# A change to a kernel

A Trainium2 kernel in raw Bass. Each change is traced through the code before it is run; then its result is given, and at the end why.

## The inputs

From the reference program:

~~~python
kernel_name = 'mk_prb_d1_jaxref_r8_0dc7c0'
_drawn_inputs = setup_inputs
def setup_inputs(seed: int=0):
    np.random.seed(seed)
    _w = jnp.asarray
    def _L0_attn_setup():
        import jax, jax.numpy as jnp
        import numpy as np
        HEADS = 16
        DIM_HEAD = 64
        RMS_EPS = 1e-12
        key = jax.random.key(seed)
        k1, k2, k3 = jax.random.split(key, 3)
        b, n, dim = (2, 256, 128)
        dim_inner = HEADS * DIM_HEAD
        x = jax.random.normal(k1, (b, n, dim), dtype=jnp.float32)
        gamma = jnp.ones((dim,), dtype=jnp.float32)
        w_qkv = jax.random.normal(k2, (dim, 3 * dim_inner), dtype=jnp.float32) * dim ** (-0.5)
        w_out = jax.random.normal(k3, (dim_inner, dim), dtype=jnp.float32) * dim_inner ** (-0.5)
        return {'x': x, 'gamma': gamma, 'w_qkv': w_qkv, 'w_out': w_out}
    _L0_attn_in = _L0_attn_setup()
    def _L0_ffn_setup():
        import jax, jax.numpy as jnp
        import numpy as np
        B, S, D, F, E = (2, 256, 128, 512, 8)
        LN_EPS = 1e-05
        def _layer_norm(x, gamma, beta):
            mu = jnp.mean(x, axis=-1, keepdims=True)
            var = jnp.mean(jnp.square(x - mu), axis=-1, keepdims=True)
            return (x - mu) * jax.lax.rsqrt(var + LN_EPS) * gamma + beta
        key = jax.random.key(seed)
        ks = jax.random.split(key, 8)
        def xavier(k, shape):
            fan_in, fan_out = (shape[-1], shape[-2])
            a = jnp.sqrt(6.0 / (fan_in + fan_out))
            return jax.random.uniform(k, shape, jnp.float32, -a, a)
        return {'tgt': jax.random.normal(ks[0], (B, S, D), jnp.float32), 'Wr': xavier(ks[1], (E, D)), 'br': jnp.zeros((E,), jnp.float32), 'W1': xavier(ks[2], (E, F, D)), 'b1': jnp.zeros((E, F), jnp.float32), 'W2': xavier(ks[3], (E, D, F)), 'b2': jnp.zeros((E, D), jnp.float32), 'gamma': jnp.ones((D,), jnp.float32), 'beta': jnp.zeros((D,), jnp.float32)}
    _L0_ffn_in = _L0_ffn_setup()
    _d = {'L0_attn_x': _L0_attn_in['x'], 'L0_attn_gamma': _L0_attn_in['gamma'], 'L0_attn_w_qkv': _L0_attn_in['w_qkv'], 'L0_attn_w_out': _L0_attn_in['w_out'], 'L0_ffn_Wr': _L0_ffn_in['Wr'], 'L0_ffn_br': _L0_ffn_in['br'], 'L0_ffn_W1': _L0_ffn_in['W1'], 'L0_ffn_b1': _L0_ffn_in['b1'], 'L0_ffn_W2': _L0_ffn_in['W2'], 'L0_ffn_b2': _L0_ffn_in['b2'], 'L0_ffn_gamma': _L0_ffn_in['gamma'], 'L0_ffn_beta': _L0_ffn_in['beta']}
    _x0 = _d['L0_attn_x']
    _d['L0_attn_x'] = jax.random.normal(jax.random.fold_in(jax.random.key(seed), 1), (4, 1024, 128), dtype=_x0.dtype)
    del _x0
    return _d
def setup_inputs(seed=0):
    import zlib
    import numpy as np
    out = dict(_drawn_inputs(seed))
    spreads = {'L0_attn_gamma': (1.0, 0.2),
     'L0_ffn_br': (0.0, 0.1),
     'L0_ffn_b1': (0.0, 0.1),
     'L0_ffn_b2': (0.0, 0.1),
     'L0_ffn_gamma': (1.0, 0.2),
     'L0_ffn_beta': (0.0, 0.1)}
    factors = {}
    for name, (base, spread) in spreads.items():
        noise = np.random.default_rng([zlib.crc32(name.encode()), seed]).standard_normal(out[name].shape)
        drawn = base * np.exp(spread * noise) if base else spread * noise
        out[name] = jnp.asarray(drawn.astype(out[name].dtype))
    for name, factor in factors.items():
        out[name] = (out[name] * factor).astype(out[name].dtype)
    return out
~~~

## The kernel

This version passes the check below. Parts that the changes do not touch are left out, as marked.

~~~python
from contextlib import ExitStack
import concourse.bass as bass
from concourse import mybir
# ... lines 4 to 9 stand in the diff
I32 = mybir.dt.int32
U32 = mybir.dt.uint32
P = 128
BANK = 512
LN_EPS = 1e-5
RMS_EPS = 1e-12
TINY = 1e-30
MASKED = -1e30
def attention_and_experts(nc, x, attn_gamma, w_qkv, w_out, w_router, b_router,
                          w1, b1, w2, b2, ffn_gamma, ffn_beta, out):
    BATCH, SEQ, D = x.shape
    EXPERTS, FF, _ = w1.shape
    HEAD = 64
    HEADS = w_out.shape[0] // HEAD
    PAIRS = HEADS // 2
    TILES = SEQ // P
    ALL_TILES = BATCH * TILES
    GROUP = BANK // P
    FT = FF // P
    SCALE = float(HEAD) ** -0.5
# ... lines 30 to 32 left out
    with ExitStack() as whole:
        def sb(ctx, name, shape, dt=F32):
            return ctx.enter_context(nc.sbuf_tensor(name, shape, dt))
        def ps(ctx, name, shape, dt=F32):
            return ctx.enter_context(nc.psum_tensor(name, shape, dt))
        def sem(name):
            return whole.enter_context(nc.semaphore(name))
# ... lines 40 to 43 left out
        ident = sb(whole, "ident", [P, P])
# ... lines 45 to 51 left out
        RT = ALL_TILES // REGIONS
        REGION = 2 * RT + EXPERTS - 1
        SORTED = REGIONS * REGION
        sorted_x = nc.dram_tensor("sorted_x", [SORTED * P, D], F32).ap()
# ... lines 56 to 87 left out
        waited = sem("waited")
# ... lines 89 to 99 left out
        def qkv_weights(sp, hp):
            src = w_qkv.rearrange("d (s h c) -> d s h c", s=3, c=P)
            sp.dma_start(w_raw[:], src[:, :, bass.ds(hp, 1)].rearrange("d s h c -> d (s h) c")
                         ).then_inc(qkv_loaded, 16)
        with ExitStack() as ph1:
            LOAD = 3
# ... lines 106 to 124 left out
            before = sb(ph1, "before", [P, EXPERTS, EXPERTS])
# ... lines 126 to 149 left out
            base = sb(ph1, "base", [P, EXPERTS])
            ends = sb(ph1, "ends", [P, EXPERTS])
            small = sb(ph1, "small", [P, EXPERTS, EXPERTS])
            slot = sb(ph1, "slot", [P, RT, EXPERTS])
# ... lines 154 to 158 left out
            rows = w2_raw[:, 0:2].rearrange("p a b -> p (a b)")[:, 0:2 * LOAD * D].rearrange(
# ... lines 160 to 163 left out
            bank = [ps(ph1, f"bank{i}", [P, BANK]) for i in range(4)]
# ... lines 165 to 212 left out
            with nc.Block() as block:
                @block.sync
                def _(sp):
                    for b in range(BATCH):
                        sp.dma_start(acc[:, b * TILES:(b + 1) * TILES],
                                     x_tiles[:, b * TILES:(b + 1) * TILES]).then_inc(x_loaded[b], 16)
                    qkv_weights(sp, 0)
                    sp.wait_ge(set_up, 1)
                    flat = sorted_x.rearrange("(p a) d -> p (a d)", p=P)
                    width = SORTED * P // 13
                    for i in range(13):
                        sp.dma_start(flat[:, i * width:(i + 1) * width], zeros[:]).then_inc(zeroed, 16)
                    src = sorted_x.rearrange("(j p) d -> p j d", p=P)
                    def load(m, slot):
                        sp.wait_ge(rows_turned, m * LOAD + 1)
                        sp.dma_start(rows[:, slot], src[:, bass.ds(m * LOAD, LOAD)]).then_inc(rows_loaded[slot], 16)
                    sp.wait_ge(turned, units.index(("w2", 1)) + 1)
                    loads = REGION // LOAD
                    for r in range(REGIONS):
                        sp.wait_ge(scattered[r], 16 * 2 * RT)
# ... lines 233 to 243 left out
                def _(pool):
# ... lines 245 to 253 left out
                    pool.affine_select(out=ident[:], in_=ident[:], pattern=[[1, P]], compare_op=ALU.is_equal,
                                       fill=0.0, base=0, channel_multiplier=-1).then_inc(set_up, 1)
                    pool.affine_select(out=earlier[:], in_=earlier[:], pattern=[[1, P]], compare_op=ALU.is_gt,
                                       fill=0.0, base=0, channel_multiplier=-1).then_inc(set_up, 1)
                    pool.affine_select(out=before[:], in_=before[:], pattern=[[1, EXPERTS], [-1, EXPERTS]],
                                       compare_op=ALU.is_gt, fill=0.0, base=0,
                                       channel_multiplier=0).then_inc(set_up, 1)
# ... lines 261 to 270 left out
                def _(act):
# ... lines 272 to 277 left out
                    half = EXPERTS * FT // 2
                    for i in range(2):
                        act.dma_start(w1_raw[:, i * half:(i + 1) * half],
                                      w1_src[:, i * half:(i + 1) * half]).then_inc(w1_loaded[i], 16)
                    act.dma_start(w2_raw[:], w2.rearrange("e d f -> d e f")).then_inc(w2_loaded, 16)
                    act.dma_start(b2_all[:], b2.partition_broadcast(P)).then_inc(b2_loaded, 16)
                    def normed(b):
                        act.wait_ge(xn_ready, b + 1)
                        if b >= 2:
                            act.wait_ge(turned, units.index(("n", (b - 1) * per_batch - 1)) + 1)
                        for t in range(TILES):
                            ins = act.activation(nrm[:, b % 2, t], xn[:, b * TILES + t], ACT.Copy,
                                                 scale=nscale[:, b * TILES + t:b * TILES + t + 1])
                        ins.then_inc(nrm_ready, 1)
                    def evacuate(u):
                        kind, n = units[u]
                        src = bank[u % 4]
                        act.wait_ge(turned, u + 1)
                        cols = slice(n * BANK, (n + 1) * BANK)
                        if kind == "w1":
                            act.activation(w1T_hi[:, n], src[:], ACT.Copy).then_inc(act_read, 1)
                        elif kind == "n":
                            act.activation(nT[:, cols], src[:], ACT.Copy, scale=agamma[:, 0:1])
                            act.activation(nT_hi[:, cols], src[:], ACT.Copy,
                                           scale=agamma[:, 0:1]).then_inc(act_read, 1)
                        elif kind == "wr":
                            act.activation(wrT[:], src[:, 0:EXPERTS], ACT.Copy).then_inc(bank_free[u % 4], 1)
                        elif kind == "xn":
                            if n >= 2:
                                act.wait_ge(logits_done, n - 1)
                            act.activation(xnT[:, n % 2], src[:], ACT.Copy).then_inc(bank_free[u % 4], 1)
                        elif kind == "w2":
                            act.activation(w2T[:, n].rearrange("p f d -> p (f d)"), src[:],
                                           ACT.Copy).then_inc(bank_free[u % 4], 1)
                        elif kind == "b1":
                            act.activation(b1T[:], src[:, 0:EXPERTS * FT], ACT.Copy).then_inc(bank_free[u % 4], 1)
# ... lines 314 to 348 left out
                    def rows_to_hi(j, k):
                        act.wait_ge(rows_turned, j + 1 + (LOAD + 1))
                        act.activation(rowsT_hi[:, k % 2], turned_rows[k % 2], ACT.Copy).then_inc(rows_hi, 1)
                    act.wait_ge(set_up, 7)
                    act.sem_inc(waited, 1)
# ... lines 354 to 357 left out
                def _(dve):
# ... lines 359 to 363 left out
                    dve.sem_inc(rows_turned, LOAD + 1)
                    dve.sem_inc(expert_copied, 4)
                    for n in range(RESULTS):
                        dve.sem_inc(expert_stored[n], 16)
# ... lines 368 to 394 left out
                    def lower(u):
                        kind, n = units[u]
                        src = bank[u % 4]
# ... lines 398 to 400 left out
                        if kind == "w1":
                            dve.tensor_tensor(w1T_lo[:, n], src[:], w1T_hi[:, n].bitcast(F32),
                                              ALU.subtract).then_inc(bank_free[u % 4], 1)
                        else:
                            cols = slice(n * BANK, (n + 1) * BANK)
                            dve.scalar_tensor_tensor(out=nT_lo[:, cols], in0=src[:], scalar=agamma[:, 0:1],
                                                     in1=nT_hi[:, cols].bitcast(F32), op0=ALU.mult,
                                                     op1=ALU.subtract).then_inc(bank_free[u % 4], 1)
                    def router(r):
                        over = [P, RT, EXPERTS]
                        shape4 = [P, RT, EXPERTS, EXPERTS]
                        dve.wait_ge(logits_done, (r + 1) * RT // GROUP)
# ... lines 413 to 428 left out
                        dve.tensor_tensor(gap[:], two[:, 1], two[:, 0], ALU.subtract).then_inc(exp_asked, 1)
# ... lines 430 to 484 left out
                    dve.sem_inc(set_up, 1)
# ... lines 486 to 488 left out
                    def rows_to_lo(j, k):
                        dve.wait_ge(rows_hi, j + 1)
                        dve.tensor_tensor(rowsT_lo[:, k % 2], turned_rows[k % 2], rowsT_hi[:, k % 2].bitcast(F32),
                                          ALU.subtract).then_inc(rows_split, 1)
                    def step(j, k, i):
# ... lines 494 to 499 left out
                        if has(j, i, 0):
                            dve.wait_ge(hidden_done, j + 1)
                            dve.tensor_copy(hidden[:, k % 2], bank[k % 2][:]).then_inc(hidden_copied, 1)
                        if has(j, i, -2):
                            dve.wait_ge(expert_stored[(k - 2) % RESULTS], times(k - 2, i, RESULTS) * 16 + 16)
                            dve.wait_ge(expert_out, j - 1)
                            dve.tensor_tensor(result[:, (k - 2) % RESULTS], obank[k % 2][:],
                                              b2_all[:, bass.ds(e, 1)].rearrange("p e d -> p (e d)"),
                                              ALU.add).then_inc(expert_copied, 1)
                    expert_steps(dve, step)
                @block.tensor
                def _(pe):
                    def turn(u):
# ... lines 513 to 515 left out
                        dst = bank[u % 4]
# ... lines 517 to 532 left out
                        else:
                            b = n // per_batch
                            pe.wait_ge(xn_ready if kind == "xn" else nrm_ready, b + 1)
                            for q in range(GROUP):
                                t = n * GROUP + q
                                src = xn[:, t] if kind == "xn" else nrm[:, b % 2, t % TILES]
# ... lines 539 to 578 left out
                    pe.sem_inc(waited, 1)
                    tile_experts = {}
                    def turn_rows(j, k, i):
                        slot = k // LOAD % 2
                        if k % LOAD == 0:
                            pe.wait_ge(rows_loaded[slot], times(k, i, 2 * LOAD) * 16 + 16)
                        pe.transpose(turned_rows[k % 2], rows[:, slot, k % LOAD], ident[:]).then_inc(rows_turned, 1)
# ... lines 586 to 618 left out
                    expert_steps(pe, step)
        wout_loaded = sem("wout_loaded")
        wqk_hi_done = sem("wqk_hi_done")
        wqk_split = sem("wqk_split")
        mask_zeroed = sem("mask_zeroed")
# ... lines 624 to 643 stand in the diff
        y_added = sem("y_added")
        stored = sem("stored")
        small2_loaded = sem("small2_loaded")
        group_taken = sem("group_taken")
        gathered = sem("gathered")
        x_again = sem("x_again")
        comb_step = sem("comb_step")
# ... lines 651 to 658 stand in the diff
            probs = sb(ph2, "probs", [P, RING, BANK])
            p_hi = sb(ph2, "p_hi", [P, RING, BANK], F32R)
            p_lo = sb(ph2, "p_lo", [P, RING, BANK], F32R)
            heads = sb(ph2, "heads", [HEAD + 1, 2, SEQ])
# ... lines 663 to 672 stand in the diff
            places = sb(ph2, "places", [P, 2 * GROUP], U32)
            two_y = sb(ph2, "two_y", [P, 2 * GROUP, D])
            x_row = sb(ph2, "x_row", [P, GROUP, D])
            gstat = sb(ph2, "gstat", [P, GROUP, 6])
            gmom = sb(ph2, "gmom", [P, GROUP, 2])
            gvar = sb(ph2, "gvar", [P, 3, GROUP])
            gsc = sb(ph2, "gsc", [P, 4, GROUP])
            max_ps = ps(ph2, "max_ps", [P, 2, BANK])
            score_ps = [ps(ph2, f"score_ps{i}", [P, BANK]) for i in range(2)]
            head_ps = ps(ph2, "head_ps", [P, SEQ])
            misc_ps = [ps(ph2, f"misc_ps{i}", [P, BANK]) for i in range(2)]
            chunks = [(half, j, max(half * BANK, j * P))
                      for half, keys in ((0, (0, 3, 1, 2)), (1, (0, 7, 1, 6, 2, 5, 4, 3))) for j in keys]
            LAST = [3, 11]
# ... lines 687 to 700 stand in the diff
            COMBINE_STEPS = 11 + RSQRT_STEPS
            Y_AT = [6, 9, 10]
            y_units = [(0, 3), (3, 3), (6, 2)]
            CUT = 11
            MISC_KINDS = ("project", "shift", "y")
            TAKEN_LATER = {"project_lo": "project", "add": "y"}
            def beside(g, c, last):
                order, at = [], g * CH + c
# ... lines 709 to 735 stand in the diff
                if (g, c) in COMBINE_AT:
                    order.append(("combine", COMBINE_AT.index((g, c)), 0))
                if g == G - 3 and c == 10 and not last:
                    order.append(("weights", 0, 0))
                if at >= LAG:
                    order.append(("pv", (at - LAG) // CH, (at - LAG) % CH))
                return order
            def numbered(order, n):
                out_, place = [], {}
                for o in order:
                    if o[0] in MISC_KINDS:
                        place[o] = n
                        out_.append((*o, n))
                        n += 1
                    elif o[0] in TAKEN_LATER:
                        out_.append((*o, place[(TAKEN_LATER[o[0]], *o[1:])]))
                    else:
                        out_.append((*o, None))
                return out_
# ... lines 755 to 762 stand in the diff
            first_units = misc_units(before_loop)
            MISC0 = len(first_units)
            def plan(last):
                order = []
                for at in range(CUT, G * CH + (LAG if last else CUT)):
                    order += beside(at // CH, at % CH, last)
                if last:
                    order += [(kind, G - 1, n) for n in range(len(y_units)) for kind in ("y", "add")]
                return numbered(order, MISC0)
# ... lines 772 to 786 stand in the diff
                return hp * (G * 2) + (g * 2 + half)
            def n_y(hp, g, n):
                return hp * (G * len(y_units)) + (g * len(y_units) + n)
            def n_batch(hp, p):
# ... lines 791 to 796 left out
            with nc.Block() as block:
                @block.sync
                def _(sp):
                    def out_weights(hp):
                        src = w_out.rearrange("(h s c) d -> c h s d", s=2, c=HEAD)
                        sp.dma_start(wo[0:HEAD, :, 0:D], src[:, bass.ds(hp, 1)].rearrange("c h s d -> c (h s) d")
                                     ).then_inc(wout_loaded, 16)
                    def copies(hp, p):
                        i = p % 2
                        sp.wait_ge(hi_done, n_batch(hp, p) * 8 + 8)
                        for s in range(2):
                            k_hi, q_hi = k_a[i][s][0:HEAD, :].bitcast(F32), q_a[i][s][0:HEAD, :].bitcast(F32)
                            sp.dma_start(k_a[i][s][HEAD:P, :].bitcast(F32), k_hi).then_inc(copies_done, 16)
# ... lines 810 to 819 stand in the diff
                                sp.wait_ge(group_taken, hp + 1)
                                sp.dma_start(x_row[:], x_tiles[:, bass.ds(hp * GROUP, GROUP)]).then_inc(x_again, 16)
                            if o[0] == "project" and o[1] == BATCH - 1 and o[2] == 5 and not last:
                                sp.wait_ge(misc_ready, n_misc(hp, o[3]) + 1)
                                qkv_weights(sp, hp + 1)
                            if o[0] == "y" and o[1:3] == (G - 1, len(y_units) - 1) and not last:
                                sp.wait_ge(misc_ready, n_misc(hp, o[3]) + 1)
                                out_weights(hp + 1)
                        if last:
                            sp.wait_ge(comb_step, PAIRS * COMBINE_STEPS)
                            for p in range(BATCH):
                                sp.wait_ge(y_added, n_y(hp, 2 * p + 1, len(y_units) - 1) + 3)
                                sp.dma_start(out_tiles[:, p * TILES:(p + 1) * TILES],
                                             acc[:, p * TILES:(p + 1) * TILES]).then_inc(stored, 16)
                            sp.wait_ge(stored, 16 * BATCH)
                    run(walk, sp)
# ... lines 836 to 857 stand in the diff
                                n = o[1] - 1
                                pool.wait_ge(group_taken, hp + 1)
                                pool.sem_inc(waited, 1)
                                pool.indirect_dma_start(
                                    two_y[:, n], None, sorted_y,
                                    bass.IndirectOffsetOnAxis(ap=places[:, n:n + 1], axis=0)).then_inc(gathered, 16)
                            if o[0] != "score":
                                continue
# ... lines 866 to 886 stand in the diff
                    act.sem_inc(probs_ready, 2)
                    act.sem_inc(heads_out[0], 1)
                    act.sem_inc(heads_out[1], 1)
                    def w_hi(hp):
                        act.wait_ge(qkv_loaded, hp * 16 + 16)
                        act.activation(wqk_hi[:], w_raw[:, 0:2], ACT.Copy).then_inc(wqk_hi_done, 1)
                    def project(hp, p, n, u):
                        i = p % 2
                        act.wait_ge(misc_ready, n_misc(hp, u) + 1)
                        src = misc_ps[u % 2]
                        if n < 4:
                            dst, cols = (q_a, k_a)[n // 2][i], slice(n % 2 * BANK, (n % 2 + 1) * BANK)
                            for s in range(2):
                                act.activation(dst[s][0:HEAD, cols], src[s * HEAD:(s + 1) * HEAD, :],
                                               ACT.Copy).then_inc(hi_done, 1)
                        else:
                            t = (n - 4) * GROUP
                            act.activation(v_hi[i][:, t:t + GROUP, :, 0:HEAD],
                                           src[:].rearrange("p (t s c) -> p t s c", s=2, c=HEAD),
# ... lines 906 to 914 stand in the diff
                            kind, g, c, u = o
                            if kind == "score":
                                half, j, q0 = chunks[c]
                                width = (half + 1) * BANK - q0
                                act.wait_ge(scores_ready, n_chunk(hp, g, c) + 1)
                                act.wait_ge(pv_done, n_chunk(hp, g, c) + 1)
                                for p in (probs, p_hi):
                                    ins = act.activation(p[:, (g * CH + c) % RING, 0:width],
                                                         score_ps[(g * CH + c) % 2][:, 0:width], ACT.Exp,
                                                         scale=SCALE)
# ... lines 925 to 931 left out
                            elif kind == "pv" and c in LAST:
                                half = LAST.index(c)
                                cols = slice(half * BANK, (half + 1) * BANK)
                                act.wait_ge(pv_done, n_chunk(hp, g, c) + 1 + RING)
                                act.activation(heads[:, g % 2, cols], head_ps[0:HEAD + 1, cols],
                                               ACT.Copy).then_inc(heads_out[half], 1)
                    run(walk, act)
                @block.vector
                def _(dve):
                    def w_lo(hp):
                        dve.wait_ge(wqk_hi_done, hp + 1)
                        dve.tensor_tensor(wqk_lo[:], w_raw[:, 0:2], wqk_hi[:].bitcast(F32),
                                          ALU.subtract).then_inc(wqk_split, 1)
                    def project(hp, p, n, u):
                        i = p % 2
                        if n >= 4:
                            t = (n - 4) * GROUP
                            dve.wait_ge(v_hi_done, n_batch(hp, p) * 2 + (n - 3))
                            dve.tensor_tensor(v_lo[i][:, t:t + GROUP],
                                              misc_ps[u % 2][:].rearrange("p (t s c) -> p t s c", s=2, c=HEAD),
                                              v_hi[i][:, t:t + GROUP, :, 0:HEAD].bitcast(F32),
                                              ALU.subtract).then_inc(v_done, 1)
                            return
                        cols = slice(n % 2 * BANK, (n % 2 + 1) * BANK)
                        src = misc_ps[u % 2]
                        for s in range(2):
                            dve.wait_ge(hi_done, n_batch(hp, p) * 8 + (n * 2 + s + 1))
                            hi = (q_a, k_a)[n // 2][i][s][0:HEAD, cols].bitcast(F32)
                            lo = q_a[i][s][HEAD:P, cols] if n < 2 else k_b[i][s][0:HEAD, cols]
# ... lines 961 to 991 stand in the diff
                            dve.wait_ge(small2_loaded, 32)
                            dve.wait_ge(x_again, hp * 16 + 16)
                            dve.tensor_copy(gsc[:, 0], mean[:, toks])
                            dve.tensor_copy(gsc[:, 1], rstd[:, toks])
# ... lines 996 to 1002 left out
                        elif part in (2, 3):
                            if part == 2:
                                dve.wait_ge(gathered, hp * (16 * 2 * GROUP) + 16 * 2 * GROUP)
# ... lines 1006 to 1012 left out
                        elif part == 5:
                            dve.sem_inc(waited, 1)
# ... lines 1015 to 1027 left out
                        else:
                            dve.tensor_tensor(x_row[:], x_row[:], fbeta[:].unsqueeze(1).broadcast_to(over),
                                              ALU.add).then_inc(comb_step, 1)
# ... lines 1031 to 1033 left out
                    def denominators(hp, g, n, u):
                        t0, tiles = y_units[n]
                        src = misc_ps[u % 2][:, 0:tiles * (D + 1)].rearrange("p (t d) -> p t d", t=tiles)
                        dve.wait_ge(misc_ready, n_misc(hp, u) + 1)
                        dve.reciprocal(rden[:, u % 2, 0:tiles], src[:, :, D]).then_inc(recip_done, 1)
                    def add_y(hp, g, n, u):
                        t0, tiles = y_units[n]
                        src = misc_ps[u % 2][:, 0:tiles * (D + 1)].rearrange("p (t d) -> p t d", t=tiles)
                        dve.wait_ge(recip_done, n_y(hp, g, n) + 1)
                        for t in range(tiles):
                            row = acc[:, g // 2 * TILES + t0 + t]
# ... lines 1045 to 1047 left out
                    dve.sem_inc(pv_done, RING)
                    dve.sem_inc(y_added, 2)
                    w_lo(0)
                    def walk(hp, order, last):
                        for o in order:
# ... lines 1053 to 1055 left out
                            elif kind == "project_lo":
                                project(hp, g, c, u)
                            elif kind == "weights":
                                w_lo(hp + 1)
                            elif kind == "y":
# ... lines 1061 to 1082 stand in the diff
                    def misc_read(hp, kind, g, n):
                        if kind == "project" and n < 4:
                            pe.wait_ge(lo_done, n_batch(hp, g) * 4 + (n + 1))
# ... lines 1086 to 1092 stand in the diff
                        if u >= 2:
                            misc_read(hp, *units[u - 2])
                        if 0 <= u - MISC0 < 2:
                            kind, g, n = misc_units(plan(False))[u - MISC0 - 2]
                            misc_read(hp, kind, g - (BATCH if kind == "project" else G), n)
                        return misc_ps[u % 2]
                    def project(hp, p, n, u):
                        toks = (p % BATCH) * SEQ
                        dst = misc_bank(hp, u)
                        if n < 4:
# ... lines 1103 to 1108 left out
                            ins = pe.matmul(dst[:], wqk_lo[:, w], nT_hi[:, cols], start=False, stop=True)
                        else:
                            for q in range(GROUP):
                                t0 = toks + ((n - 4) * GROUP + q) * P
                                ins = pe.matmul(dst[:, q * P:(q + 1) * P], nT[:, t0:t0 + P], w_raw[:, 2],
                                                start=True, stop=True)
# ... lines 1115 to 1136 stand in the diff
                        dst = score_ps[(g * CH + c) % 2][:, 0:(half + 1) * BANK - q0]
# ... lines 1138 to 1157 stand in the diff
                            pe.wait_ge(v_done, n_batch(hp, g // 2) * 2 + 2)
                        slot, cols = (g * CH + c) % RING, slice(q0, (half + 1) * BANK)
                        pe.matmul(head_ps[0:HEAD + 1, cols], v_hi[i][:, j, s], p_hi[:, slot, 0:width],
                                  start=(j == 0), stop=False)
                        pe.matmul(head_ps[0:HEAD, cols], v_lo[i][:, j, s], p_hi[:, slot, 0:width],
# ... lines 1163 to 1165 left out
                    def project_out(hp, g, n, u):
                        t0, tiles = y_units[n]
                        dst = misc_bank(hp, u)
                        if n == 0:
                            pe.wait_ge(heads_out[0], hp * G + (g + 2))
                            pe.wait_ge(heads_out[1], hp * G + (g + 2))
                            if g == 0:
                                pe.wait_ge(wout_loaded, hp * 16 + 16)
                        for t in range(tiles):
                            q0 = (t0 + t) * P
                            ins = pe.matmul(dst[:, t * (D + 1):(t + 1) * (D + 1)], heads[:, g % 2, q0:q0 + P],
                                            wo[:, g % 2], start=True, stop=True)
                        ins.then_inc(misc_ready, 1)
# ... lines 1179 to 1198 left out
def kernel(**inputs):
# ... lines 1200 to 1205 left out
    for name in _INS:
        a = _np.ascontiguousarray(inputs[name])
        arrays[f"in_{name}_dram"] = a
        args.append(nc.dram_tensor(f"in_{name}_dram", a.shape, _mybir.dt.from_np(a.dtype), kind="ExternalInput").ap())
    for i, (shape, dtype) in enumerate(_OUTS):
        dt = _mybir.dt.from_np(_np.dtype(dtype))
        args.append(nc.dram_tensor(f"out_{i}_dram", shape, dt, kind="ExternalOutput").ap())
# ... lines 1213 to 1216 left out
~~~

## The check

Each version is built for the chip and then run in the instruction-level simulator with its race detector on. The run must end, and the outputs must be finite and agree with the reference within bounds. A version can fail by a data race, a semaphore race, a deadlock, NaN or inf, wrong values, a read of memory that it has not written, or a refusal by the build. The simulator fills memory that was never written with NaN and refuses most reads of bytes that still belong to an earlier tile.

## Change 1, to the kernel above

~~~diff
--- before.py
+++ after.py
@@ -4,6 +4,7 @@
 ALU = mybir.AluOpType
 ACT = mybir.ActivationFunctionType
 AX_X = mybir.AxisListType.X
+AX_XY = mybir.AxisListType.XY
 F32 = mybir.dt.float32
 F32R = mybir.dt.float32r
 BF16 = mybir.dt.bfloat16
@@ -624,20 +625,17 @@
         attn_consts = sem("attn_consts")
         max_scores = sem("max_scores")
         max_taken = sem("max_taken")
-        max_split = sem("max_split")
-        max_step = sem("max_step")
         misc_ready = sem("misc_ready")
         hi_done = sem("hi_done")
         lo_done = sem("lo_done")
         v_hi_done = sem("v_hi_done")
         v_done = sem("v_done")
-        pool_split = sem("pool_split")
-        dve_split = sem("dve_split")
+        p_split = sem("p_split")
         copies_done = sem("copies_done")
-        shift_done = sem("shift_done")
+        shift_turned = sem("shift_turned")
+        shift_done = [sem(f"shift_done{i}") for i in range(2)]
         scores_ready = sem("scores_ready")
         probs_ready = sem("probs_ready")
-        diag_masked = sem("diag_masked")
         pv_done = sem("pv_done")
         heads_out = [sem(f"heads_out{i}") for i in range(2)]
         recip_done = sem("recip_done")
@@ -651,8 +649,8 @@
         with ExitStack() as ph2:
             q_a = [[sb(ph2, f"q_a{i}{s}", [P, SEQ], F32R) for s in range(2)] for i in range(2)]
             k_a = [[sb(ph2, f"k_a{i}{s}", [P, SEQ], F32R) for s in range(2)] for i in range(2)]
-            q_b = [[sb(ph2, f"q_b{i}{s}", [HEAD + 2, SEQ], F32R) for s in range(2)] for i in range(2)]
-            k_b = [[sb(ph2, f"k_b{i}{s}", [HEAD + 2, SEQ], F32R) for s in range(2)] for i in range(2)]
+            q_b = [[sb(ph2, f"q_b{i}{s}", [HEAD + 1, SEQ], F32R) for s in range(2)] for i in range(2)]
+            k_b = [[sb(ph2, f"k_b{i}{s}", [HEAD + 1, SEQ], F32R) for s in range(2)] for i in range(2)]
             v_hi = [sb(ph2, f"v_hi{i}", [P, TILES, 2, HEAD + 1], F32R) for i in range(2)]
             v_lo = [sb(ph2, f"v_lo{i}", [P, TILES, 2, HEAD], F32R) for i in range(2)]
             RING = 6
@@ -663,10 +661,10 @@
             wqk_hi = sb(ph2, "wqk_hi", [P, 2, P], F32R)
             wqk_lo = sb(ph2, "wqk_lo", [P, 2, P], F32R)
             wo = sb(ph2, "wo", [HEAD + 1, 2, D + 1])
-            mask = sb(ph2, "mask", [P, SEQ])
-            unread = sb(ph2, "unread", [P, 2, BANK], BF16)
+            ident16 = sb(ph2, "ident16", [P, P], BF16)
+            later = sb(ph2, "later", [P, P], BF16)
             row_max = sb(ph2, "row_max", [P, 2, TILES])
-            shift = sb(ph2, "shift", [P, 2, TILES, 2], F32R)
+            shift = sb(ph2, "shift", [GROUP, 2, P], F32R)
             rden = sb(ph2, "rden", [P, 2, 4])
             fgamma = sb(ph2, "fgamma", [P, D])
             fbeta = sb(ph2, "fbeta", [P, D])
@@ -687,14 +685,15 @@
             CH = len(chunks)
             DIAG = [q0 == j * P for _, j, q0 in chunks]
             WIDTH = [(half + 1) * BANK - q0 for half, _, q0 in chunks]
-            BY_DVE = [DIAG[c] and WIDTH[c] > 2 * P for c in range(CH)]
             LAG = 4
-            SPLIT_LAG = 2
+            CONSTS = 7
             G = BATCH * 2
-            max_parts = [(0, 0), (1, 0), (2, 0), (3, 0), (4, 0), (5, 0), (4, BANK), (6, 0), (5, BANK), (7, 0),
-                         (6, BANK), (7, BANK)]
-            MAX_AT = list(range(CH))
-            assert len(max_parts) == CH and CH % 2 == 0
+            max_parts = [(0, 0), (1, 1), (2, 0), (3, 1), (7, None), (6, None), (5, None), (4, None)]
+            MAX_AT = [0, 1, 2, 3, 4, 6, 8, 10]
+            PARTS = len(max_parts)
+            BEFORE = [-1, -1, 0, 1, 3, 4, 5, 6]
+            HALF_MAX = [3, PARTS - 1]
+            assert CH % 2 == 0
             PROJECT_AT = [{0: 0, 1: 1, 3: 2, 5: 3}, {1: 4, 5: 5}]
             GATHER_AT = [(1, c) for c in (6, 7, 8, 9, 10, 11)] + [(2, c) for c in (1, 3, 5)]
             COMBINE_AT = [(g, c) for g in (3, 4, 5) for c in (0, 2, 3, 6, 7, 10, 11)][:10 + RSQRT_STEPS]
@@ -709,27 +708,17 @@
                 final = G if last else 2 * G
                 if g < final:
                     order.append(("score", g, c))
-                if g < final and c == 1:
-                    order.append(("max_lo", g, 1))
                 if g + 1 < final and c in MAX_AT:
                     order.append(("max", g + 1, MAX_AT.index(c)))
-                if at >= SPLIT_LAG and (at - SPLIT_LAG) // CH < final:
-                    order.append(("low", (at - SPLIT_LAG) // CH, (at - SPLIT_LAG) % CH))
-                if g < final and c == 0:
-                    order.append(("max_hi", g, 1))
-                if g + 1 < final and c == 4:
-                    order.append(("max_hi", g + 1, 0))
-                if g + 1 < final and c == 5:
-                    order.append(("max_lo", g + 1, 0))
                 if c in PROJECT_AT[g % 2] and (g // 2 + 1) * 2 < final:
                     order.append(("project", g // 2 + 1, PROJECT_AT[g % 2][c]))
                     order.append(("project_lo", *order[-1][1:]))
                 if g and g < final and c in Y_AT:
                     order.append(("y", g - 1, Y_AT.index(c)))
                     order.append(("add", g - 1, Y_AT.index(c)))
-                if g + 1 < final and c == 8:
+                if g + 1 < final and c == 7:
                     order.append(("shift", g + 1, 0))
-                if g < final and c == 2:
+                if g < final and c == 1:
                     order.append(("shift", g, 1))
                 if (g, c) in GATHER_AT:
                     order.append(("gather", GATHER_AT.index((g, c)), 0))
@@ -755,8 +744,8 @@
             def misc_units(order):
                 return [o[:3] for o in order if o[0] in MISC_KINDS]
             before_loop = ([(kind, 0, n) for n in range(6) for kind in ("project", "project_lo")]
-                           + [("max", 0, m) for m in range(len(max_parts))]
-                           + [("max_hi", 0, 0), ("max_lo", 0, 0), ("shift", 0, 0)])
+                           + [("max", 0, m) for m in range(PARTS)]
+                           + [("shift", 0, 0)])
             for c in range(CUT):
                 before_loop += beside(0, c, False)
             before_loop = numbered(before_loop, 0)
@@ -772,15 +761,9 @@
             MISC = len(misc_units(plan(False)))
             assert MISC % 2 == 0
             def n_max(hp, g, m):
-                return hp * (G * len(max_parts)) + (g * len(max_parts) + m)
+                return hp * (G * PARTS) + (g * PARTS + m)
             def n_chunk(hp, g, c):
                 return hp * (G * CH) + (g * CH + c)
-            def n_diag(hp, g, c):
-                return hp * (G * sum(DIAG)) + (g * sum(DIAG) + sum(DIAG[:c]))
-            def n_dve(hp, g, c):
-                return hp * (G * sum(BY_DVE)) + (g * sum(BY_DVE) + sum(BY_DVE[:c]))
-            def n_pool(hp, g, c):
-                return hp * (G * (CH - sum(BY_DVE))) + (g * (CH - sum(BY_DVE)) + c - sum(BY_DVE[:c]))
             def n_misc(hp, u):
                 return hp * MISC + u
             def n_half(hp, g, half):
@@ -810,10 +793,17 @@
                             sp.dma_start(q_b[i][s][0:HEAD, :].bitcast(F32), q_hi).then_inc(copies_done, 16)
                     sp.dma_start(fgamma[:], ffn_gamma.partition_broadcast(P)).then_inc(small2_loaded, 16)
                     sp.dma_start(fbeta[:], ffn_beta.partition_broadcast(P)).then_inc(small2_loaded, 16)
-                    sp.wait_ge(attn_consts, 2)
+                    sp.wait_ge(attn_consts, 1)
                     out_weights(0)
+                    def lay_shift(hp, g, half):
+                        sp.wait_ge(shift_turned, n_half(hp, g, half) + 1)
+                        row = q_b[g // 2 % 2][g % 2][HEAD:HEAD + 1, half * BANK:(half + 1) * BANK]
+                        sp.dma_start(row.bitcast(F32).rearrange("o (t p) -> o t p", p=P),
+                                     shift[:, half].bitcast(F32)).then_inc(shift_done[half], 16)
                     def walk(hp, order, last):
                         for o in order:
+                            if o[0] == "shift":
+                                lay_shift(hp, o[1], o[2])
                             if o[0] == "project" and o[2] == 3:
                                 copies(hp, o[1])
                             if o[0] == "gather" and o[1] == 0:
@@ -836,22 +826,22 @@
                 @block.gpsimd
                 def _(pool):
                     pool.memset(wo[:], 0.0).then_inc(mask_zeroed, 1)
-                    pool.memset(mask[:], 0.0).then_inc(mask_zeroed, 1)
                     for i in range(2):
                         pool.memset(v_hi[i][:, :, :, HEAD:HEAD + 1].bitcast(F32), 1.0).then_inc(mask_zeroed, 1)
+                    pool.memset(later[:], 0.0).then_inc(mask_zeroed, 1)
                     pool.wait_ge(mask_zeroed, 4)
-                    tri = mask[:, SEQ - P:SEQ]
-                    pool.affine_select(out=tri, in_=tri, pattern=[[-1, P]], compare_op=ALU.is_ge, fill=MASKED,
-                                       base=0, channel_multiplier=1).then_inc(attn_consts, 1)
-                    pool.wait_ge(attn_consts, 1)
                     pool.memset(wo[HEAD:HEAD + 1, :, D:D + 1], 1.0).then_inc(attn_consts, 1)
-                    n = 2
+                    n = 1
                     for i in range(2):
                         for s in range(2):
                             pool.wait_ge(attn_consts, n)
-                            pool.memset(k_b[i][s][HEAD:HEAD + 2, :].bitcast(F32), 1.0).then_inc(attn_consts, 1)
+                            pool.memset(k_b[i][s][HEAD:HEAD + 1, :].bitcast(F32), 1.0).then_inc(attn_consts, 1)
                             n += 1
                     pool.wait_ge(attn_consts, n)
+                    pool.tensor_copy(ident16[:], ident[:]).then_inc(attn_consts, 1)
+                    pool.affine_select(out=later[:], in_=later[:], pattern=[[1, P]], compare_op=ALU.is_ge,
+                                       fill=MASKED, base=0, channel_multiplier=-1).then_inc(attn_consts, 1)
+                    pool.wait_ge(attn_consts, CONSTS)
                     def walk(hp, order, last):
                         for o in order:
                             if o[0] == "gather" and o[1]:
@@ -866,21 +856,10 @@
                             _, g, c, _ = o
                             slot = (g * CH + c) % RING
                             pool.wait_ge(probs_ready, n_chunk(hp, g, c) + 1 + 2)
-                            if DIAG[c]:
-                                pool.sem_inc(waited, 1)
-                                for tile in (probs[:, slot, 0:P], p_hi[:, slot, 0:P].bitcast(F32)):
-                                    out_tile = p_hi[:, slot, 0:P] if tile.tensor.name == "p_hi" else tile
-                                    ins = pool.affine_select(out=out_tile, in_=tile, pattern=[[1, P]],
-                                                             compare_op=ALU.is_ge, fill=0.0, base=0,
-                                                             channel_multiplier=-1)
-                                ins.then_inc(diag_masked, 1)
-                            if not BY_DVE[c]:
-                                if DIAG[c]:
-                                    pool.wait_ge(diag_masked, n_diag(hp, g, c) + 1)
-                                w = WIDTH[c]
-                                pool.tensor_tensor(p_lo[:, slot, 0:w], probs[:, slot, 0:w],
-                                                   p_hi[:, slot, 0:w].bitcast(F32),
-                                                   ALU.subtract).then_inc(pool_split, 1)
+                            w = WIDTH[c]
+                            pool.tensor_tensor(p_lo[:, slot, 0:w], probs[:, slot, 0:w],
+                                               p_hi[:, slot, 0:w].bitcast(F32),
+                                               ALU.subtract).then_inc(p_split, 1)
                     run(walk, pool)
                 @block.scalar
                 def _(act):
@@ -906,9 +885,8 @@
                                            ACT.Copy).then_inc(v_hi_done, 1)
                     def shifts(hp, g, half, u):
                         act.wait_ge(misc_ready, n_misc(hp, u) + 1)
-                        dst = q_b[g // 2 % 2][g % 2]
-                        act.activation(dst[HEAD:HEAD + 2, half * BANK:(half + 1) * BANK], misc_ps[u % 2][0:2, :],
-                                       ACT.Copy).then_inc(shift_done, 1)
+                        act.activation(shift[:, half], misc_ps[u % 2][0:GROUP, 0:P], ACT.Copy,
+                                       scale=-1.0).then_inc(shift_turned, 1)
                     w_hi(0)
                     def walk(hp, order, last):
                         for o in order:
@@ -961,31 +939,13 @@
                             ins = dve.tensor_tensor(lo, src[s * HEAD:(s + 1) * HEAD, :], hi, ALU.subtract)
                         ins.then_inc(lo_done, 1)
                     def maximum(hp, g, m):
-                        t, k0 = max_parts[m]
-                        width = min((t + 1) * P - k0, BANK)
-                        end = SEQ if (t + 1) * P <= k0 + BANK else SEQ - P
-                        if g == 0 and m == 0:
-                            dve.wait_ge(attn_consts, 1)
+                        t, bank = max_parts[m]
                         dve.wait_ge(max_scores, n_max(hp, g, m) + 1)
-                        if g or m >= 2:
-                            dve.wait_ge(max_taken, n_max(hp, g, m) - 1)
-                        dve.sem_inc(waited, 1)
-                        so_far = row_max[:, g % 2, t:t + 1]
-                        dve.tensor_tensor_reduce(out=unread[:, m % 2, 0:width], in0=max_ps[:, m % 2, 0:width],
-                                                 in1=mask[:, end - width:end], scale=1.0,
-                                                 scalar=so_far if k0 else MASKED, op0=ALU.add, op1=ALU.max,
-                                                 accum_out=so_far).then_inc(max_taken, 1)
-                    def max_hi(hp, g, half):
-                        rows = slice(half * GROUP, (half + 1) * GROUP)
-                        dve.wait_ge(max_taken, n_max(hp, g, max_parts.index((3, 0) if half == 0 else (7, BANK))) + 1)
-                        dve.tensor_scalar(shift[:, g % 2, rows, 0], row_max[:, g % 2, rows], -1.0, None,
-                                          ALU.mult).then_inc(max_step, 1)
-                    def max_lo(hp, g, half):
-                        rows = slice(half * GROUP, (half + 1) * GROUP)
-                        dve.wait_ge(max_step, n_half(hp, g, half) + 1)
-                        dve.scalar_tensor_tensor(out=shift[:, g % 2, rows, 1], in0=row_max[:, g % 2, rows],
-                                                 scalar=-1.0, in1=shift[:, g % 2, rows, 0].bitcast(F32),
-                                                 op0=ALU.mult, op1=ALU.subtract).then_inc(max_split, 1)
+                        if bank is None:
+                            src, axes = max_ps[:, :, 0:(t + 1) * P // 2], AX_XY
+                        else:
+                            src, axes = max_ps[:, bank, 0:(t + 1) * P], AX_X
+                        dve.tensor_reduce(row_max[:, g % 2, t:t + 1], src, axes, ALU.max).then_inc(max_taken, 1)
                     def combine(hp, part):
                         toks, over = bass.ds(hp * GROUP, GROUP), [P, GROUP, D]
                         if part == 0:
@@ -1061,22 +1021,11 @@
                                 denominators(hp, g, c, u)
                             elif kind == "add":
                                 add_y(hp, g, c, u)
-                            elif kind == "max_hi":
-                                max_hi(hp, g, c)
-                            elif kind == "max_lo":
-                                max_lo(hp, g, c)
                             elif kind == "gather" and g == 0:
                                 dve.tensor_copy(places[:].rearrange("p (n q) -> p n q", n=2),
                                                 slots[:, :, bass.ds(hp * GROUP, GROUP)]).then_inc(group_taken, 1)
                             elif kind == "combine":
                                 combine(hp, g)
-                            elif kind == "low" and BY_DVE[c]:
-                                half, j, q0 = chunks[c]
-                                slot, width = (g * CH + c) % RING, (half + 1) * BANK - q0
-                                dve.wait_ge(diag_masked, n_diag(hp, g, c) + 1)
-                                dve.tensor_tensor(p_lo[:, slot, 0:width], probs[:, slot, 0:width],
-                                                  p_hi[:, slot, 0:width].bitcast(F32),
-                                                  ALU.subtract).then_inc(dve_split, 1)
                     run(walk, dve)
                 @block.tensor
                 def _(pe):
@@ -1086,7 +1035,7 @@
                         elif kind == "project":
                             pe.wait_ge(v_done, n_batch(hp, g) * 2 + (n - 3))
                         elif kind == "shift":
-                            pe.wait_ge(shift_done, n_half(hp, g, n) + 1)
+                            pe.wait_ge(shift_turned, n_half(hp, g, n) + 1)
                         else:
                             pe.wait_ge(y_added, n_y(hp, g, n) + 3)
                     def misc_bank(hp, u):
@@ -1115,22 +1064,31 @@
                         ins.then_inc(misc_ready, 1)
                     def max_scores_of(hp, g, m):
                         i, s = g // 2 % 2, g % 2
-                        t, k0 = max_parts[m]
-                        k1 = min((t + 1) * P, k0 + BANK)
+                        t, bank = max_parts[m]
                         if m == 0 and s == 0:
                             pe.wait_ge(copies_done, n_batch(hp, g // 2) * 64 + 64)
                             pe.wait_ge(lo_done, n_batch(hp, g // 2) * 4 + 4)
-                        if g or m >= 2:
-                            pe.wait_ge(max_taken, n_max(hp, g, m) - 1)
-                        pe.matmul(max_ps[:, m % 2, 0:k1 - k0], q_a[i][s][:, t * P:(t + 1) * P],
-                                  k_a[i][s][:, k0:k1], start=True, stop=True).then_inc(max_scores, 1)
+                        if m == 0 and g == 0:
+                            pe.wait_ge(attn_consts, CONSTS)
+                        if g or BEFORE[m] >= 0:
+                            pe.wait_ge(max_taken, n_max(hp, g, BEFORE[m]) + 1)
+                        elif m == 0:
+                            pe.wait_ge(max_taken, n_max(hp, 0, 0))
+                        rows = q_a[i][s][:, t * P:(t + 1) * P]
+                        for b in (0, 1) if bank is None else (bank,):
+                            w = (t + 1) * P // 2 if bank is None else (t + 1) * P
+                            k0 = b * w if bank is None else 0
+                            last = bank is not None or b == 1
+                            ins = pe.matmul(max_ps[:, b, 0:w], rows, k_a[i][s][:, k0:k0 + w],
+                                            start=True, stop=not last)
+                            if last:
+                                ins = pe.matmul(max_ps[:, b, w - P:w], later[:], ident16[:], start=False, stop=True)
+                        ins.then_inc(max_scores, 1)
                     def shifts(hp, g, half, u):
                         dst = misc_bank(hp, u)
-                        pe.wait_ge(max_split, n_half(hp, g, half) + 1)
-                        for q in range(GROUP):
-                            ins = pe.transpose(dst[0:2, q * P:(q + 1) * P],
-                                               shift[:, g % 2, half * GROUP + q, :].bitcast(F32), ident[:])
-                        ins.then_inc(misc_ready, 1)
+                        pe.wait_ge(max_taken, n_max(hp, g, HALF_MAX[half]) + 1)
+                        pe.transpose(dst[0:GROUP, 0:P], row_max[:, g % 2, half * GROUP:(half + 1) * GROUP],
+                                     ident[:]).then_inc(misc_ready, 1)
                     def score(hp, g, c):
                         half, j, q0 = chunks[c]
                         i, s = g // 2 % 2, g % 2
@@ -1138,20 +1096,19 @@
                         keys, qs = slice(j * P, (j + 1) * P), slice(q0, (half + 1) * BANK)
                         pe.wait_ge(probs_ready, n_chunk(hp, g, c) + 1)
                         if g == 0 and c == 0:
-                            pe.wait_ge(attn_consts, 6)
+                            pe.wait_ge(attn_consts, CONSTS)
                         if j == 0:
-                            pe.wait_ge(shift_done, n_half(hp, g, half) + 1)
+                            pe.wait_ge(shift_done[half], hp * (16 * G) + (16 * g + 16))
                         pe.matmul(dst, k_a[i][s][:, keys], q_a[i][s][:, qs], start=True, stop=False)
-                        pe.matmul(dst, k_b[i][s][:, keys], q_b[i][s][:, qs], start=False,
-                                  stop=True).then_inc(scores_ready, 1)
+                        ins = pe.matmul(dst, k_b[i][s][:, keys], q_b[i][s][:, qs], start=False, stop=not DIAG[c])
+                        if DIAG[c]:
+                            ins = pe.matmul(dst[:, 0:P], ident16[:], later[:], start=False, stop=True)
+                        ins.then_inc(scores_ready, 1)
                     def values(hp, g, c):
                         half, j, q0 = chunks[c]
                         i, s = g // 2 % 2, g % 2
                         width = (half + 1) * BANK - q0
-                        if BY_DVE[c]:
-                            pe.wait_ge(dve_split, n_dve(hp, g, c) + 1)
-                        else:
-                            pe.wait_ge(pool_split, n_pool(hp, g, c) + 1)
+                        pe.wait_ge(p_split, n_chunk(hp, g, c) + 1)
                         if j == 0:
                             pe.wait_ge(heads_out[half], hp * G + (g + 1))
                         if c == 0:
~~~

### Trace

1. The diff, hunk by hunk.
- `AX_XY` is added.
- Semaphores: `p_split`, `shift_turned` and `shift_done[0..1]` replace six old ones.
- `q_b` and `k_b` shrink to 65 partitions.
- `mask` and `unread` go; bf16 `ident16` and `later` come; `shift` becomes [4, 2, 128].
- New constants: `CONSTS = 7`, eight `max_parts`, `MAX_AT`, `BEFORE`, `HALF_MAX`.
- Schedule: `max_hi`, `max_lo` and `low` go; shifts move to c=7 and c=1; `before_loop` and `n_max` use `PARTS`.
- SP: a new `lay_shift` DMA from `shift` into row 64 of `q_b`.
- Pool: new constants; diagonal masking goes; all `p_lo` work moves here.
- ACT `shifts` writes `shift` with scale -1.
- DVE `maximum` becomes `tensor_reduce`, with its waits cut.
- PE: mask matmuls into `max_ps` and `score_ps`, one transpose of `row_max`, new waits.

2. Constants. `mask_zeroed` counts wo, two `v_hi` memsets and `later`: 4, which matches the wait. `attn_consts` counts the wo corner 1, `k_b` 2 to 5, the `ident16` copy 6 and the `affine_select` 7. The last two have no wait between them, but every reader waits for 7, which needs both. SP's wait for 1 is the wo corner, alone in flight because the next memset waits for 1. `ident` was written in phase 1. `later` is memset before its select, ordered by `mask_zeroed`.

3. Mask orientation. `later[p, c]` keeps 0 where c - p >= 0 and holds -1e30 elsewhere.
- Score: `ident16.T @ later` = `later[key, query]`, masked where query < key.
- Max: `later.T @ ident16` gives out[q, k] = `later[k, q]`, masked where q < k.
- For t=7, w=512 and bank 1 holds keys 512..1023; columns 384:512 are keys 896..1023, tile 7's diagonal.
- For t=4, w=320 and bank 1 holds keys 320..639; columns 192:320 are keys 512..639.
- Diagonal chunks have q0 = j·128, so `dst[:, 0:P]` is the diagonal block.
- The mask matmuls use `start=False` on columns just written by their own group, so they add. Exp of a masked score is 0.

4. Shift value. The ACT Copy into F32R rounds -max and the low part is gone. The rounded shift is the same for every key of a query, so it cancels against the denominator row. The scaled error is tiny and cannot overflow. Layout: the transpose gives `dst[t, p]` = `row_max[p, half*4+t]`, and the DMA writes column t·128+p of the half. Half 0 uses parts 0..3 (tiles 0..3) and half 1 uses parts 4..7, so `HALF_MAX` waits for counts 8g+4 and 8g+8. The DMA moves F32 to F32 with no cast. Its destination keeps one partition in dim 0.

5. `max_ps` reuse. The PE wait is 8g + BEFORE[m] + 1.
- m=0 needs 8g, all of the previous group, whose part 7 read both banks. m=1 needs the same.
- m=2 (bank 0) needs part 0 and m=3 (bank 1) needs part 1.
- m=4 needs part 3, and m=5..7 each need the part before.
- For g=0, m=0 the `elif` waits for `n_max(hp,0,0)` = hp·64. For g=0, m=1 there is no wait, but PE has just passed m=0's wait.
- The loop runs from at=11, so the next pair's first group appears as g=8, where `g` is true. At hp=0 that waits for 64.
Both banks are covered on every trip.

6. `row_max` overwrite, with the DVE waits removed. `maximum(g+2, 0)` writes column 0 of `row_max[:, g%2]` at (g+1, c=0). The readers were the transposes of shift(g,0) at (g-1, 7) and shift(g,1) at (g, 1). DVE waits on `max_scores`, raised by a later PE matmul. A transpose is a matmul, and the Trainium skill, "PSUM — Partial Sum Buffer", states that matmuls start and complete in program order. So both reads are finished.

7. Schedule feasibility. Shift(g+1,0) at c=7 needs part 3, issued at c=3. Shift(g,1) at c=1 needs part 7, issued at c=10 of g-1. Score j=0 of half 1 is chunk 4, after c=1. Score (g,0) comes after (g-1,7). In `before_loop`, group 0's maxima and shift(0,0) come first, and shift(1,0) falls at c=7 < CUT. The number of misc units is unchanged and `BEFORE`-style lookback is index based. No wait cycle appears.

8. `shift_done[half]` counting. Each group makes one DMA per half, so the wait hp·128 + 16g + 16 is the (g+1)-th DMA. Can two be in flight on one semaphore? DMA(g+1,half) follows `shift_turned`, then `misc_ready`, then PE's transpose. For half 0 that transpose is at (g,7), after score(g,0) waited for DMA(g,0) in full. For half 1 it is at (g+1,1), after score(g,4). One DMA is in flight per semaphore.

9. `shift[:, half]` overwrite by ACT while the previous DMA reads. ACT waits `misc_ready`, raised by the transpose that step 8 places after PE's full wait on the earlier DMA. That chain orders it.

10. Row 64 of `q_b` overwritten by DMA. `q_b[i][s]` recurs every 4 groups. The last readers are the score matmuls of g-4, which precede the transpose on PE, and the DMA follows through ACT. The `copies` DMA touches rows 0..63 only. Every row-64 column read by a score is written first: half 0 at chunk 0, half 1 at chunk 4. Row 64 of `k_b` is memset under `attn_consts` 7.

11. Is `shift_turned` or `misc_ready` ambiguous? The order is (0,0), (0,1) at c=1, (1,0) at c=7, (1,1), which matches `n_half` = 2g+half. It has a single incrementing engine. `misc_read` uses it to release the misc bank, and the ACT Copy is that bank's only reader.

12. `p_split`. Pool alone increments once per chunk, after `probs_ready` n+3 (preset 2). `values` waits n+1, and that transitively covers `p_hi`. The `p_lo` slot rewrite follows ACT's `pv_done` wait on n+1 (preset RING), which means pv(n-6) is done. The `probs` slot rewrite is ordered after pool's read by the chain `pv_done`, `p_split`. The only wait in the removed pool block was on `diag_masked`, and no in-place write remains.

13. Legality. `tensor_reduce` reads one PSUM input across both banks with XY. The Trainium skill, "Advanced Engine Details and Errata", says trn2 permits multi-bank PSUM reads in one instruction. It reads only columns 0:w, all written. Pool touches SBUF only. Each matmul stays within 512 columns. The bf16 mask matmul joins an f32r group in fp32 PSUM, and on mixed dtypes within a group the Trainium skill does not say, so this stays open. -1e30 fits bf16. The bank 0 matmul closes with `stop=True`. SBUF shrinks by the 4 KiB `mask` and 2 KiB `unread`.

14. Weighing. No certain fault was found. The possible ones, in the order met, are a build objection to the mixed-dtype group or the 1-partition DMA view, then a detector complaint over the PE-order chains of steps 6 and 10. The riskiest new access is the `lay_shift` DMA pair with `shift`. It is closed by `pe.wait_ge(shift_done[half], hp * (16 * G) + (16 * g + 16))` ahead of the next transpose. The version is expected to pass.

Verdict before the run: it passes the check (chance of passing: 66 in 100).

### Result

The version passed the check. It also gave the right result on a Trainium2 chip.

## Why change 1 passed

A near version failed with a data race:

~~~text
RaceCondition: Single-core race (core 0)
READ(ident16) without proper synchronization with prior op WRITE(ident16) which is Pool instruction #91, but this READ is only synchronized with Pool instructions through #86.
Prior Instruction I-3072 :  PL TensorCopy wait:S[attn_consts]>=5 out=[dt.bfloat16@ident16_set:[[128, 128], [1, 128]]] in=[dt.float32@ident_set:[[128, 128], [1, 128]]]  update:S[attn_consts]++1
[cut]
~~~

From that version to this one:

~~~diff
--- before.py
+++ after.py
@@ -1069,4 +1069,6 @@
                             pe.wait_ge(copies_done, n_batch(hp, g // 2) * 64 + 64)
                             pe.wait_ge(lo_done, n_batch(hp, g // 2) * 4 + 4)
+                        if m == 0 and g == 0:
+                            pe.wait_ge(attn_consts, CONSTS)
                         if g or BEFORE[m] >= 0:
                             pe.wait_ge(max_taken, n_max(hp, g, BEFORE[m]) + 1)
~~~

The exposed place is the new pair of Pool-written constants. `max_scores_of` now issues `pe.matmul(max_ps[:, b, w - P:w], later[:], ident16[:], start=False, stop=True)`, and `before_loop` puts the eight `max` parts of group 0 ahead of the first `score`. The wait in `score`, `pe.wait_ge(attn_consts, CONSTS)`, therefore comes too late for this reader.

The rule, from the Trainium skill, "Trainium Architecture — The Big Picture": engines run in parallel and synchronize only through semaphores. `attn_consts` counts the `wo` corner (1), four `k_b` memsets (2 to 5), then the `ident16` copy and the `later` select. Only 7 covers both. The line that keeps it right is `if m == 0 and g == 0: pe.wait_ge(attn_consts, CONSTS)`.

The near version lacks those two lines. Its message names the writer, I-3072, the Pool `TensorCopy` into `ident16` with `wait:S[attn_consts]>=5`: Pool instruction #91, while the read was synchronized only through #86. The reader is cut from the message, but `ident16` has only two readers, the two mask matmuls, and the one in `score` stands behind its wait for `CONSTS` in both versions. That leaves the one in `max_scores_of`. On a chip it could read `ident16` unwritten (not run).

Before the change this function read no Pool constant; the mask was written by Pool and read by DVE, under `dve.wait_ge(attn_consts, 1)`, which the change removes.

The trace in hindsight. The forecast was right. Step 2 decided it: "every reader waits for 7, which needs both". It did not quote the new wait in `max_scores_of`, and step 14 named `lay_shift` as riskiest instead. Step 7's "`BEFORE`-style lookback" is a loose name for `units[u - 2]`, which is index based as the step says. Step 13 overstates the SBUF saving: it counts the 6 KiB removed but not `ident16` and `later` (256 bytes each per partition) or the growth of `shift` from 128 bytes to 1 KiB. Step 5's "loop runs from at=11" rests partly on `run`, which is left out; step 12 rests on left-out increments of `probs_ready` and `pv_done`. The build, simulator and chip runs settle step 13's mixed-dtype doubt and step 14's doubts about the DMA view and PE-order chains for this kernel.

To carry over. When a change hands a constant written by Pool to a new reader on another engine, find that engine's earliest read in the schedule. Check that a wait for the count covering the write stands before it, not only before a later reader.
